# A change to a kernel

A Trainium2 kernel in Tile for eight cores. Each change is traced through the code before it is run; then its result is given, and at the end why.

## The inputs

From the reference program:

~~~python
kernel_name = 'mk_rec_standalone_d1_rec_r8_6b3016'
~~~

The reference program's inputs, by name, type and shape, before any split over the cores:

~~~text
r_x: bfloat16 [512, 40, 64]
L0_rec_Wq0: bfloat16 [128, 64]
L0_rec_Wk0: bfloat16 [128, 64]
L0_rec_Wv0: bfloat16 [128, 64]
L0_rec_Wr0: bfloat16 [128, 64]
L0_rec_lnw0: bfloat16 [128]
L0_rec_lnb0: bfloat16 [128]
L0_rec_Wq1: bfloat16 [128, 128]
L0_rec_Wk1: bfloat16 [128, 128]
L0_rec_Wv1: bfloat16 [128, 128]
L0_rec_Wr1: bfloat16 [128, 128]
L0_rec_lnw1: bfloat16 [128]
L0_rec_lnb1: bfloat16 [128]
L0_rec_Wq2: bfloat16 [128, 128]
L0_rec_Wk2: bfloat16 [128, 128]
L0_rec_Wv2: bfloat16 [128, 128]
L0_rec_Wr2: bfloat16 [128, 128]
L0_rec_lnw2: bfloat16 [128]
L0_rec_lnb2: bfloat16 [128]
L0_rec_Wf: bfloat16 [1, 5120]
L0_rec_bf: bfloat16 [1]
~~~

## The kernel

This version passes the check below. Lines that stand in the diff are not repeated here, as marked.

~~~python
import concourse.bass as bass
from concourse import mybir
FP = mybir.dt.float32
BF = mybir.dt.bfloat16
U32 = mybir.dt.uint32
AF = mybir.ActivationFunctionType
OP = mybir.AluOpType
ET = mybir.EngineType
P0 = "L0_rec_"
B, F, E = 64, 40, 64
CHUNKS = [(9 * i, 3, 3) for i in range(7)] + [(63, 1, 1)]
NBLK = 22
EPS = 1e-5
def input_shard_spec():
    return {"r_x": (("core_a", "core_b", "hbm"), None, None)}
def kernel(tc, ins, outs):
    nc = tc.nc
    x = ins["r_x"]
    out = outs[0]
    xt = x[:, :, :].rearrange("b f i -> (b f) i")
    nchunk = len(CHUNKS)
    with (
        tc.sbuf_pool(name="const", bufs=1) as cp,
        tc.sbuf_pool(name="work", bufs=1) as wp,
        tc.psum_pool(name="ps", bufs=6) as ps,
        tc.psum_pool(name="ps2", bufs=1) as ps2,
        tc.manual_schedule(engines={ET.PE, ET.DVE, ET.Activation, ET.Pool, ET.SP}),
    ):
        w0 = cp.tile([128, 4, E], BF, name="w0")
        wn = cp.tile([128, 2, 4, 128], BF, name="wn")
        lnrow = cp.tile([128, 128], BF, name="lnrow")
# ... lines 32 to 54 stand in the diff
        warm = cp.tile([128, 512], BF, name="warm")
        nc.vector.memset(warm[:].bitcast(U32), 0)
        identf = cp.tile([128, 128], FP, name="identf")
        nc.gpsimd.affine_select(
            out=identf[:], in_=onesf[:], pattern=[[1, 128]], compare_op=OP.is_equal,
# ... lines 60 to 66 stand in the diff
        mk0 = cp.tile([128, 3], FP, name="mk0")
# ... lines 68 to 74 stand in the diff
            qT.append(wp.tile([128, nb * bs], BF, name=f"qT{c}"))
            hT.append(wp.tile([128, nb * bs + 8], BF, name=f"hT{c}"))
            vt.append(wp.tile([128, nb, 2, 65], BF, name=f"vt{c}"))
            ec.append(wp.tile([bs, 2, nb * 40], BF, name=f"ec{c}"))
            Ex.append(wp.tile([bs, 2 * nb * bs + 8], BF, name=f"Ex{c}"))
# ... lines 80 to 86 stand in the diff
            b0, nb, bpb = CHUNKS[c]
            bs = bpb * 40
            eng.memset(kx[c][:].bitcast(U32), 0)
            eng.memset(vt[c][:, :, :, 64:65], 1.0)
        def init_small(c, eng):
            b0, nb, bpb = CHUNKS[c]
            bs = bpb * 40
            eng.memset(hT[c][:, nb * bs :].bitcast(U32), 0)
# ... lines 95 to 226 stand in the diff
            if bpb == 1:
                dst, s = full, src
# ... lines 229 to 243 stand in the diff
            for i in range(nb):
                for b in range(bpb):
                    for hh in range(2):
                        r = slice(64 * hh, 64 * hh + 64)
                        o = (i * bpb + b) * bs
                        nc.tensor.matmul(
                            S[0:M, hh, i * 40 : i * 40 + 40],
                            kx[c][r, o : o + M],
# ... lines 252 to 269 stand in the diff
            for i in range(nb):
                for hh in range(2):
                    m = hh * nb + i
# ... lines 273 to 286 stand in the diff
            py = T["py", c] = ps.tile([128, n], FP, tag="g", name=f"py{l}_{c}")
            wr = W0T[:, 1, :] if l == 0 else W[l][0][:, 3, :]
            for i in range(nb):
                nc.tensor.matmul(
                    py[:, i * bs : i * bs + bs], tmp[c][:, i, :], ident[0:bs, 0:bs],
# ... lines 292 to 312 stand in the diff
            for i in range(nb):
                nc.tensor.matmul(st[0:M, i, 0:1], yT[c][:, i * bs : i * bs + M], meanc[:], start=True, stop=True)
                nc.tensor.matmul(st[0:M, i, 1:2], sq[c][:, i * bs : i * bs + M], meanc[:], start=True, stop=True)
            if l == 2:
# ... lines 317 to 403 stand in the diff
            in1=mask[0:120, :].unsqueeze(1).broadcast_to([120, NBLK, 3]), op=OP.mult,
        )
        pz = ps.tile([1, NBLK * 3], FP, tag="g", name="pz")
        nc.tensor.matmul(pz[:], onesf[0:120, 0:1], dm[:].rearrange("p n b -> p (n b)"), start=True, stop=True)
        ex = cp.tile([1, B], FP, name="ex")
        nc.scalar.activation(ex[:], pz[:, 0:B], AF.Exp, scale=-1.0, bias=W[3][1][:])
        e1 = cp.tile([1, B], FP, name="e1")
        nc.vector.tensor_scalar(out=e1[:], in0=ex[:], scalar1=1.0, scalar2=None, op0=OP.add)
        mine = cp.tile([1, B], BF, name="mine")
        with nc.allow_low_precision(reason="the output is bfloat16"):
            nc.vector.reciprocal(out=mine[:], in_=e1[:])
        every = cp.tile([1, 8, B], BF, name="every")
        with tc.collective(replica_groups=[list(range(8))], shared_outs=[every[:]], sems=1) as cc:
            (recv,) = cc.sems
            inc = cc.remote_dma_broadcast_einops(every[:], mine[:], remote_sem=recv, repeat="R p f -> S p R f")
            cc.wait_inc(recv, inc, acquire=[every[:]])
        nc.sync.dma_start(out=out[:, :].rearrange("n o -> o n"), in_=every[:].rearrange("p r f -> p (r f)"))
~~~

## The check

Each version is built for the chip and then run in the instruction-level simulator with its race detector on. The run must end, and the outputs must be finite and agree with the reference within bounds. A version can fail by a data race, a semaphore race, a deadlock, NaN or inf, wrong values, a read of memory that it has not written, or a refusal by the build. The simulator fills memory that was never written with NaN and refuses most reads of bytes that still belong to an earlier tile. Tile gives a tile its slot at its first write; tiles of one tag take their slots in the order in which the code first writes them, while other ready work may be reordered; a deadlock over slots is found when the kernel is built. The race detector takes semaphore waits and drains, with what follows from them, as order. Queue order serves between TensorE's matmuls and transposes, except in the row-tile case below; on another engine it does not order a compute instruction's write after an earlier compute instruction's read, whatever the distance. It also counts as data races, when nothing orders them, two engines on one PSUM bank and 32-partition quadrant, reads included; two matmuls from different row tiles of one tiling mode into one bank and quadrant; and two Pool instructions in which different Q7 cores both read or both write the same 16 partitions, the cores being counted from each operand's start partition. A wait on an engine's compute instruction covers its earlier compute instructions. Most reads of SBUF or PSUM bytes last written under another tensor's name are refused, padding included.

## Change 1, to the kernel above

~~~diff
--- before.py
+++ after.py
@@ -32,23 +32,24 @@
         wf = cp.tile([F, 128], BF, name="wf")
         bfs = cp.tile([1, 1], BF, name="bfs")
         xa = [wp.tile([120, n, 3, E], BF, name=f"xa{i}") for i, n in enumerate((1, 3, 3))]
-        x7 = wp.tile([40, 1, 1, E], BF, name="x7")
+        x7 = wp.tile([40, 1, E], BF, name="x7")
+        XG = [(0, 0), (1, 0), (1, 1), (1, 2), (2, 0), (2, 1), (2, 2)]
         def xdma(eng, i, c0, n):
-            eng.dma_start(
-                out=xa[i][:],
-                in_=xt[c0 * 360 : (c0 + n) * 360, :].rearrange("(c p k) i -> p c k i", p=120, k=3),
-            )
+            src = xt[c0 * 360 : (c0 + n) * 360, :].rearrange("(c p k) i -> p c k i", p=120, k=3)
+            eng.dma_start(out=xa[i][:], in_=src)
         xdma(nc.sync, 0, 0, 1)
         nc.scalar.dma_start(out=w0[:, 0, :], in_=ins[f"{P0}Wq0"][:, :])
-        nc.sync.dma_start(out=w0[:, 1, :], in_=ins[f"{P0}Wk0"][:, :])
-        nc.scalar.dma_start(out=w0[:, 2, :], in_=ins[f"{P0}Wv0"][:, :])
+        nc.scalar.dma_start(out=w0[:, 1, :], in_=ins[f"{P0}Wk0"][:, :])
+        nc.sync.dma_start(out=w0[:, 2, :], in_=ins[f"{P0}Wv0"][:, :])
+        nc.sync.dma_start(out=w0[:, 3, :], in_=ins[f"{P0}Wr0"][:, :])
         xdma(nc.sync, 1, 1, 3)
-        nc.sync.dma_start(out=w0[:, 3, :], in_=ins[f"{P0}Wr0"][:, :])
         xdma(nc.sync, 2, 4, 3)
-        nc.sync.dma_start(out=x7[:, 0, 0, :], in_=xt[2520:2560, :])
-        for l in (1, 2):
-            for i, n in enumerate("qkvr"):
-                nc.sync.dma_start(out=wn[:, l - 1, i, :], in_=ins[f"{P0}W{n}{l}"][:, :])
+        for i, n in enumerate("qkvr"):
+            nc.sync.dma_start(out=wn[:, 0, i, :], in_=ins[f"{P0}W{n}1"][:, :])
+        nc.sync.dma_start(out=x7[:, 0, :], in_=xt[2520:2560, :])
+        XREADY = [2300, 5000, 5000, 5000, 6000, 6000, 6000, 9500]
+        WREADY = {1: 8500, 2: 16000}
+        LNREADY = 13000
         nc.scalar.preload_act_table_set("natural_log_exp_and_others")
         onesf = cp.tile([128, 128], FP, name="onesf")
         nc.vector.memset(onesf[:], 1.0)
@@ -60,7 +61,7 @@
             fill=0.0, base=0, channel_multiplier=-1,
         )
         pwm = ps.tile([128, 512], FP, tag="g", name="pwm")
-        for i in range(8):
+        for i in range(5):
             nc.tensor.matmul(pwm[:], warm[:, 0:128], warm[:], start=True, stop=True)
         ident = cp.tile([128, 128], BF, name="ident")
         nc.vector.tensor_copy(out=ident[:], in_=identf[:])
@@ -68,7 +69,7 @@
         nc.gpsimd.affine_select(out=mk0[:], in_=onesf[:, 0:3], pattern=[[-40, 3]], compare_op=OP.is_ge, fill=0.0, base=0, channel_multiplier=1)
         mask = cp.tile([128, 3], FP, name="mask")
         nc.gpsimd.affine_select(out=mask[:], in_=mk0[:], pattern=[[40, 3]], compare_op=OP.is_ge, fill=0.0, base=39, channel_multiplier=-1)
-        kx, qT, hT, vt, ec, Ex, tmp, yT, sq, rs = ([] for _ in range(10))
+        kx, qT, hT, vt, ec, Ex, tmp, yT, sq = ([] for _ in range(9))
         for c, (b0, nb, bpb) in enumerate(CHUNKS):
             bs = bpb * 40
             kx.append(wp.tile([128, nb * bpb * bs + 8], BF, name=f"kx{c}"))
@@ -80,7 +81,6 @@
             tmp.append(wp.tile([bs, nb, 128], BF, name=f"tmp{c}"))
             yT.append(wp.tile([128, nb * bs + 8], BF, name=f"yT{c}"))
             sq.append(wp.tile([128, nb * bs + 8], BF, name=f"sq{c}"))
-            rs.append(wp.tile([bs, 128], BF, name=f"rs{c}"))
         W0T = cp.tile([128, 2, 128], BF, name="W0T")
         L0 = cp.tile([128, 128], BF, name="L0")
         def init_chunk(c, eng):
@@ -95,132 +95,144 @@
             eng.memset(Ex[c][:, 2 * nb * bs :].bitcast(U32), 0)
             eng.memset(yT[c][:, nb * bs :].bitcast(U32), 0)
             eng.memset(sq[c][:, nb * bs :].bitcast(U32), 0)
-            eng.memset(rs[c][:].bitcast(U32), 0)
         nc.vector.memset(W0T[64:128].bitcast(U32), 0)
         nc.vector.memset(L0[64:128].bitcast(U32), 0)
         init_chunk(0, nc.gpsimd)
         init_chunk(1, nc.gpsimd)
-        init_small(0, nc.vector)
-        init_small(1, nc.vector)
+        for c in range(nchunk):
+            init_small(c, nc.vector)
         nc.gpsimd.memset(lnrow[:].bitcast(U32), 0)
         for c in range(2, nchunk):
             init_chunk(c, nc.gpsimd)
         for l in range(3):
             nc.sync.dma_start(out=lnrow[2 * l : 2 * l + 1, :], in_=ins[f"{P0}lnw{l}"][:].rearrange("(o d) -> o d", o=1))
             nc.sync.dma_start(out=lnrow[2 * l + 1 : 2 * l + 2, :], in_=ins[f"{P0}lnb{l}"][:].rearrange("(o d) -> o d", o=1))
+        for i, n in enumerate("qkvr"):
+            nc.sync.dma_start(out=wn[:, 1, i, :], in_=ins[f"{P0}W{n}2"][:, :])
         nc.sync.dma_start(out=wf[:], in_=ins[f"{P0}Wf"][:, :].rearrange("o (f d) -> (o f) d", d=128))
         nc.sync.dma_start(out=bfs[:], in_=ins[f"{P0}bf"][:].rearrange("(o d) -> o d", o=1))
         cen = cp.tile([128, 128], BF, name="cen")
         onesc = cp.tile([128, 1], BF, name="onesc")
         meanc = cp.tile([128, 1], BF, name="meanc")
-        sel = cp.tile([128, 3, 128], BF, name="sel")
-        def prep0():
+        T = {}
+        def prep0_pl():
+            pl = T["pl"] = ps.tile([64, 2, 64], FP, tag="g", name="pl")
             for h in range(2):
-                pl = ps.tile([64, 64], FP, tag="g", name=f"pl{h}")
-                nc.tensor.matmul(pl[:], w0[64 * h : 64 * h + 64, 0, :], w0[64 * h : 64 * h + 64, 1, :], start=True, stop=True)
-                nc.scalar.activation(L0[0:64, 64 * h : 64 * h + 64], pl[:], AF.Identity)
-            pt = ps.tile([64, 2, 128], BF, tag="g", name="pw0")
+                nc.tensor.matmul(pl[:, h, :], w0[64 * h : 64 * h + 64, 0, :], w0[64 * h : 64 * h + 64, 1, :], start=True, stop=True)
+        def cpy(eng, dst, src):
+            if eng == "Act":
+                nc.scalar.activation(dst, src, AF.Identity)
+            else:
+                nc.vector.tensor_copy(out=dst, in_=src)
+        def prep0_pl_ev(eng):
+            cpy(eng, L0[0:64].rearrange("p (h d) -> p h d", h=2), T["pl"][:])
+        def prep0_pw():
+            pt = T["pw0"] = ps.tile([64, 2, 128], BF, tag="g", name="pw0")
             for i in range(2):
                 nc.tensor.transpose(pt[:, i, :], w0[:, 2 + i, :], ident[:])
-            nc.scalar.activation(W0T[0:64], pt[:], AF.Identity)
+        def prep0_pw_ev(eng):
+            cpy(eng, W0T[0:64], T["pw0"][:])
         def prep_const():
             nc.vector.tensor_scalar(out=cen[:], in0=identf[:], scalar1=-1.0 / 128, scalar2=None, op0=OP.add)
             nc.vector.memset(onesc[:], 1.0)
             nc.vector.memset(meanc[:], 1.0 / 128)
-            nc.vector.tensor_copy(out=sel[:], in_=identf[:, 0:3].unsqueeze(2).broadcast_to([128, 3, 128]))
-        def prep_common():
-            pln = ps.tile([128, 128], BF, tag="g", name="pln")
+        lnf = cp.tile([128, 6], FP, name="lnf")
+        lnb = cp.tile([128, 6], BF, name="lnb")
+        def prep_ln_pe():
+            pln = T["pln"] = ps.tile([128, 128], BF, tag="g", name="pln")
             nc.tensor.transpose(pln[:], lnrow[:], ident[:])
-            lnf = cp.tile([128, 6], FP, name="lnf")
-            nc.vector.tensor_copy(out=lnf[:], in_=pln[:, 0:6])
-            lnb = cp.tile([128, 6], BF, name="lnb")
-            nc.vector.tensor_copy(out=lnb[:], in_=pln[:, 0:6])
-            return lnf, lnb
-        def prep_a(l, lnf):
-            pw = ps.tile([128, 4, 128], BF, tag="g", name=f"pw{l}")
+        def prep_ln_ev():
+            nc.vector.tensor_copy(out=lnf[:], in_=T["pln"][:, 0:6])
+            nc.vector.tensor_copy(out=lnb[:], in_=T["pln"][:, 0:6])
+        def prep_w_pe(l):
+            pw = T["pw", l] = ps.tile([128, 4, 128], BF, tag="g", name=f"pw{l}")
             for i in range(4):
                 nc.tensor.transpose(pw[:, i, :], wn[:, l - 1, i, :], ident[:])
-            wl = cp.tile([128, 4, 128], BF, name=f"wl{l}")
-            nc.vector.tensor_scalar(out=wl[:], in0=pw[:], scalar1=lnf[:, 2 * l - 2 : 2 * l - 1], scalar2=None, op0=OP.mult)
-            wr = cp.tile([128, 4, 128], BF, name=f"wr{l}")
-            nc.vector.tensor_copy(out=wr[:], in_=pw[:])
-            return wl, wr
-        def prep_b(l, wl, wr, lnb):
-            pc = ps.tile([128, 4, 128], FP, tag="g", name=f"pc{l}")
-            nc.tensor.matmul(pc[:], cen[:], wl[:], start=True, stop=True)
-            WT = cp.tile([128, 4, 128], BF, name=f"WT{l}")
-            nc.vector.tensor_copy(out=WT[:], in_=pc[:])
-            pb = ps.tile([128, 2], FP, tag="g", name=f"pb{l}")
+        def prep_wl(l):
+            wl = T["wl", l] = cp.tile([128, 4, 128], BF, name=f"wl{l}")
+            nc.vector.tensor_scalar(out=wl[:], in0=T["pw", l][:], scalar1=lnf[:, 2 * l - 2 : 2 * l - 1], scalar2=None, op0=OP.mult)
+            wr = T["wr", l] = cp.tile([128, 4, 128], BF, name=f"wr{l}")
+            nc.vector.tensor_copy(out=wr[:], in_=T["pw", l][:])
+        def prep_wc(l):
+            pc = T["pc", l] = ps.tile([128, 4, 128], FP, tag="g", name=f"pc{l}")
+            nc.tensor.matmul(pc[:], cen[:], T["wl", l][:], start=True, stop=True)
+        def prep_wt(eng, l):
+            W[l] = [cp.tile([128, 4, 128], BF, name=f"WT{l}"), cp.tile([128, 1], FP, name=f"bq{l}"), cp.tile([128, 1], FP, name=f"br{l}")]
+            cpy(eng, W[l][0][:], T["pc", l][:])
+        def prep_pb(l):
+            pb = T["pb", l] = ps.tile([128, 2], FP, tag="g", name=f"pb{l}")
+            wr = T["wr", l]
             bcol = lnb[:, 2 * l - 1 : 2 * l]
             nc.tensor.matmul(pb[:, 0:1], wr[:, 0, :], bcol, start=True, stop=True)
             nc.tensor.matmul(pb[:, 1:2], wr[:, 2, :], bcol, start=True, stop=False)
             nc.tensor.matmul(pb[:, 1:2], wr[:, 3, :], bcol, start=False, stop=True)
-            bq = cp.tile([128, 1], FP, name=f"bq{l}")
-            nc.vector.tensor_scalar(out=bq[:], in0=pb[:, 0:1], scalar1=0.125, scalar2=None, op0=OP.mult)
-            br = cp.tile([128, 1], FP, name=f"br{l}")
-            nc.vector.tensor_copy(out=br[:], in_=pb[:, 1:2])
-            return WT, bq, br
-        def prep_final(lnf, lnb):
-            pf = ps.tile([128, F], BF, tag="g", name="pf")
+        def prep_bias(l):
+            nc.vector.tensor_scalar(out=W[l][1][:], in0=T["pb", l][:, 0:1], scalar1=0.125, scalar2=None, op0=OP.mult)
+            nc.vector.tensor_copy(out=W[l][2][:], in_=T["pb", l][:, 1:2])
+        def prep_f_pe():
+            pf = T["pf"] = ps.tile([128, F], BF, tag="g", name="pf")
             nc.tensor.transpose(pf[:], wf[:], ident[0:F, 0:F])
-            gl = cp.tile([128, F], BF, name="gl")
-            nc.vector.tensor_scalar(out=gl[:], in0=pf[:], scalar1=lnf[:, 4:5], scalar2=None, op0=OP.mult)
-            wfT = cp.tile([128, F], BF, name="wfT")
-            nc.vector.tensor_copy(out=wfT[:], in_=pf[:])
-            pg = ps.tile([128, F], FP, tag="g", name="pg")
-            nc.tensor.matmul(pg[:], cen[:], gl[:], start=True, stop=True)
+        def prep_f_ev():
+            gl = T["gl"] = cp.tile([128, F], BF, name="gl")
+            nc.vector.tensor_scalar(out=gl[:], in0=T["pf"][:], scalar1=lnf[:, 4:5], scalar2=None, op0=OP.mult)
+            wfT = T["wfT"] = cp.tile([128, F], BF, name="wfT")
+            nc.vector.tensor_copy(out=wfT[:], in_=T["pf"][:])
+        def prep_f_pg():
+            pg = T["pg"] = ps.tile([128, 2 * F], FP, tag="g", name="pg")
+            nc.tensor.matmul(pg[:, 0:F], cen[:], T["gl"][:], start=True, stop=True)
+            nc.tensor.matmul(pg[0:1, F : 2 * F], lnb[:, 5:6], T["wfT"][:], start=True, stop=True)
+        def prep_f_G():
             G = cp.tile([128, F], BF, name="G")
-            nc.vector.tensor_copy(out=G[:], in_=pg[:])
-            pk = ps.tile([1, F], FP, tag="g", name="pk")
-            nc.tensor.matmul(pk[:], lnb[:, 5:6], wfT[:], start=True, stop=True)
+            nc.vector.tensor_copy(out=G[:], in_=T["pg"][:, 0:F])
             ks = cp.tile([1, 1], FP, name="ks")
-            nc.vector.tensor_reduce(out=ks[:], in_=pk[:], axis=mybir.AxisListType.X, op=OP.add)
+            nc.vector.tensor_reduce(out=ks[:], in_=T["pg"][0:1, F : 2 * F], axis=mybir.AxisListType.X, op=OP.add)
             nb_ = cp.tile([1, 1], FP, name="nb_")
             nc.vector.tensor_scalar(out=nb_[:], in0=ks[:], scalar1=bfs[:], scalar2=-1.0, op0=OP.add, op1=OP.mult)
-            return G, nb_
+            W[3] = [G, nb_]
         Drs = cp.tile([120, NBLK], FP, name="Drs")
         nc.vector.memset(Drs[:, NBLK - 1 : NBLK], 0.0)
+        RL = cp.tile([120, 3, 2 * NBLK], FP, name="RL")
+        nc.vector.memset(RL[:, :, 2 * NBLK - 2 :], 1.0)
         W = {}
-        T = {}
-        def load_x(c):
+        def xt_pe(c):
             b0, nb, bpb = CHUNKS[c]
             p, k = (120, 3) if c < 7 else (40, 1)
-            if c == 7:
-                src = x7[:, 0]
-            else:
-                i, j = (0, 0) if c == 0 else ((1, c - 1) if c < 4 else (2, c - 4))
-                src = xa[i][:, j]
-            xd = wp.tile([p, k, 2, E], BF, name=f"xd{c}")
-            nc.vector.tensor_copy(out=xd[:], in_=src.unsqueeze(2).broadcast_to([p, k, 2, E]))
-            px = ps.tile([128, k, p], BF, tag="g", name=f"px{c}")
+            src = x7[:] if c == 7 else xa[XG[c][0]][:, XG[c][1]]
+            px = T["px", c] = ps.tile([128, k, p], BF, tag="g", name=f"px{c}")
             for kk in range(k):
-                nc.tensor.transpose(px[:, kk, :], xd[:, kk, :, :].rearrange("p d i -> p (d i)"), ident[0:p, 0:p])
-            nc.vector.tensor_copy(
-                out=hT[c][:, 0 : p * k].rearrange("q (p k) -> q p k", k=k),
-                in_=px[:].rearrange("q k p -> q p k"),
-            )
+                for d in range(2):
+                    nc.tensor.transpose(px[64 * d : 64 * d + 64, kk, :], src[:, kk, :], ident[0:p, 0:p])
+        def xt_ev(eng, c):
+            p, k = (120, 3) if c < 7 else (40, 1)
+            dst = hT[c][:, 0 : p * k].rearrange("q (p k) -> q k p", k=k)
+            if eng == "Act":
+                nc.scalar.activation(dst, T["px", c][:], AF.Identity)
+            else:
+                nc.vector.tensor_copy(out=dst, in_=T["px", c][:])
         def geo(c):
             b0, nb, bpb = CHUNKS[c]
             bs = bpb * 40
             return nb, bpb, bs, nb * bs, (128 if bpb == 3 else 40)
-        def A_pe(l, c):
-            nb, bpb, bs, n, M = geo(c)
-            h = hT[c]
+        def A_pq(l, c):
+            nb, bpb, bs, n, M = geo(c)
             pq = T["pq", c] = ps.tile([128, n], FP, tag="g", name=f"pq{l}_{c}")
-            nc.tensor.matmul(pq[:], L0[:] if l == 0 else W[l][0][:, 0, :], h[:, 0:n], start=True, stop=True)
-            if l > 0:
-                pk = T["pk", c] = ps.tile([128, n], FP, tag="g", name=f"pk{l}_{c}")
-                nc.tensor.matmul(pk[:], W[l][0][:, 1, :], h[:, 0:n], start=True, stop=True)
+            nc.tensor.matmul(pq[:], L0[:] if l == 0 else W[l][0][:, 0, :], hT[c][:, 0:n], start=True, stop=True)
+        def A_pk(l, c):
+            nb, bpb, bs, n, M = geo(c)
+            pk = T["pk", c] = ps.tile([128, n], FP, tag="g", name=f"pk{l}_{c}")
+            nc.tensor.matmul(pk[:], W[l][0][:, 1, :], hT[c][:, 0:n], start=True, stop=True)
+        def A_pv(l, c):
+            nb, bpb, bs, n, M = geo(c)
             pv = T["pv", c] = ps.tile([128, nb, 128], FP, tag="g", name=f"pv{l}_{c}")
             wv = W0T[:, 0, :] if l == 0 else W[l][0][:, 2, :]
             for i in range(nb):
-                nc.tensor.matmul(pv[0:M, i, :], h[:, i * bs : i * bs + M], wv, start=True, stop=True)
-        def A_q(l, c):
+                nc.tensor.matmul(pv[0:M, i, :], hT[c][:, i * bs : i * bs + M], wv, start=True, stop=True)
+        def A_q(eng, l, c):
             if l == 0:
                 nc.scalar.activation(qT[c][:], T["pq", c][:], AF.Identity, scale=0.125)
             else:
                 nc.scalar.activation(qT[c][:], T["pq", c][:], AF.Identity, bias=W[l][1][:], scale=0.125)
-        def A_k(l, c):
+        def A_k(eng, l, c):
             nb, bpb, bs, n, M = geo(c)
             src = hT[c][:, 0:n] if l == 0 else T["pk", c][:]
             full = kx[c][:, 0 : nb * bpb * bs]
@@ -229,15 +241,20 @@
             else:
                 dst = bass.AP(full.tensor, full.offset, [list(full.ap[0]), [360, nb], [160, 3], [1, 40]])
                 s = src.rearrange("p (n b j) -> p n b j", b=3, j=40)
-            if l == 0:
+            if eng == "Act":
+                nc.scalar.activation(dst, s, AF.Identity)
+            elif eng == "DVE":
                 nc.vector.tensor_copy(out=dst, in_=s)
             else:
+                nc.gpsimd.tensor_scalar(out=dst, in0=s, scalar1=1.0, scalar2=None, op0=OP.mult)
+        def A_v(eng, l, c):
+            nb, bpb, bs, n, M = geo(c)
+            dst = vt[c][0:bs, :, :, 0:64]
+            s = T["pv", c][0:bs].rearrange("p n (h d) -> p n h d", h=2)
+            if eng == "Act":
                 nc.scalar.activation(dst, s, AF.Identity)
-        def A_v(l, c):
-            nb, bpb, bs, n, M = geo(c)
-            nc.vector.tensor_copy(
-                out=vt[c][0:bs, :, :, 0:64], in_=T["pv", c][0:bs].rearrange("p n (h d) -> p n h d", h=2)
-            )
+            else:
+                nc.vector.tensor_copy(out=dst, in_=s)
         def B_pe(l, c):
             nb, bpb, bs, n, M = geo(c)
             S = T["S", c] = ps2.tile([128, 2, 512], FP, tag="S", name=f"S{l}_{c}")
@@ -252,18 +269,18 @@
                             qT[c][r, i * bs + b * 40 : i * bs + b * 40 + 40],
                             start=(b == 0), stop=(b == bpb - 1),
                         )
-        def B_exp(l, c):
+        def B_exp(eng, l, c):
             nb, bpb, bs, n, M = geo(c)
             nc.scalar.activation(ec[c][:], T["S", c][0:bs, :, 0 : nb * 40], AF.Exp)
-        def B_ex(l, c):
+        def B_ex(b, eng, l, c):
             nb, bpb, bs, n, M = geo(c)
             ev = ec[c][:].rearrange("p h (n j) -> p (h n) j", j=40)
             Ev = Ex[c][:, 0 : 2 * n].rearrange("p (m q) -> p m q", q=bs)
-            for b in range(bpb):
-                nc.gpsimd.tensor_scalar(
-                    out=Ev[:, :, b * 40 : b * 40 + 40], in0=ev, scalar1=mask[0:bs, b : b + 1],
-                    scalar2=1.0, op0=OP.mult, op1=OP.mult,
-                )
+            e = nc.gpsimd if eng == "Pool" else nc.vector
+            e.tensor_scalar(
+                out=Ev[:, :, b * 40 : b * 40 + 40], in0=ev, scalar1=mask[0:bs, b : b + 1],
+                scalar2=1.0, op0=OP.mult, op1=OP.mult,
+            )
         def C_pe(l, c):
             nb, bpb, bs, n, M = geo(c)
             O = T["O", c] = ps.tile([128, nb, 2, 65], FP, tag="g", name=f"O{l}_{c}")
@@ -273,14 +290,19 @@
                     nc.tensor.matmul(
                         O[0:M, i, hh, :], Ex[c][:, m * bs : m * bs + M], vt[c][0:bs, i, hh, :], start=True, stop=True,
                     )
-        def C_dve(l, c):
-            nb, bpb, bs, n, M = geo(c)
-            rl = wp.tile([bs, nb * 2], FP, tag=f"rl{c}", name=f"rl{l}_{c}")
+        def rl_of(l, c):
+            nb, bpb, bs, n, M = geo(c)
+            return RL[0:bs, l, 6 * c : 6 * c + 2 * nb]
+        def C_rl(eng, l, c):
+            nb, bpb, bs, n, M = geo(c)
             ov = T["O", c][0:bs].rearrange("p n h d -> p (n h) d")
-            nc.vector.reciprocal(out=rl[:], in_=ov[:, :, 64])
+            nc.vector.reciprocal(out=rl_of(l, c), in_=ov[:, :, 64])
+        def C_tmp(eng, l, c):
+            nb, bpb, bs, n, M = geo(c)
+            ov = T["O", c][0:bs].rearrange("p n h d -> p (n h) d")
             nc.vector.tensor_tensor(
                 out=tmp[c][:].rearrange("p n (h d) -> p (n h) d", h=2), in0=ov[:, :, 0:64],
-                in1=rl[:].unsqueeze(2).broadcast_to([bs, 2 * nb, 64]), op=OP.mult,
+                in1=rl_of(l, c).unsqueeze(2).broadcast_to([bs, 2 * nb, 64]), op=OP.mult,
             )
         def D_pe(l, c):
             nb, bpb, bs, n, M = geo(c)
@@ -292,21 +314,32 @@
                     start=(i == 0), stop=False, skip_group_check=True,
                 )
             nc.tensor.matmul(py[:], wr, hT[c][:, 0:n], start=False, stop=True, skip_group_check=True)
-        def D_relu(l, c):
-            nb, bpb, bs, n, M = geo(c)
-            if l == 0:
+        def D_relu(eng, l, c):
+            nb, bpb, bs, n, M = geo(c)
+            if eng == "DVE":
+                if l == 0:
+                    nc.vector.tensor_scalar(out=yT[c][:, 0:n], in0=T["py", c][:], scalar1=0.0, scalar2=None, op0=OP.max)
+                else:
+                    nc.vector.tensor_scalar(out=yT[c][:, 0:n], in0=T["py", c][:], scalar1=W[l][2][:], scalar2=0.0, op0=OP.add, op1=OP.max)
+            elif l == 0:
                 nc.scalar.activation(yT[c][:, 0:n], T["py", c][:], AF.Relu)
             else:
                 nc.scalar.activation(yT[c][:, 0:n], T["py", c][:], AF.Relu, bias=W[l][2][:])
-        def D_sq(l, c):
-            nb, bpb, bs, n, M = geo(c)
-            nc.vector.tensor_tensor(out=sq[c][:, 0:n], in0=yT[c][:, 0:n], in1=yT[c][:, 0:n], op=OP.mult)
-            if l == 2:
-                yg = T["yg", c] = wp.tile([128, n], BF, name=f"yg{c}")
-                nc.vector.tensor_tensor(
-                    out=yg[:].rearrange("p (b j) -> p b j", j=40), in0=yT[c][:, 0:n].rearrange("p (b j) -> p b j", j=40),
-                    in1=W[3][0][:].unsqueeze(1).broadcast_to([128, n // 40, 40]), op=OP.mult,
-                )
+        def D_sq(eng, l, c):
+            nb, bpb, bs, n, M = geo(c)
+            if eng == "Act":
+                nc.scalar.activation(sq[c][:, 0:n], yT[c][:, 0:n], AF.Square)
+            else:
+                e = nc.gpsimd if eng == "Pool" else nc.vector
+                e.tensor_tensor(out=sq[c][:, 0:n], in0=yT[c][:, 0:n], in1=yT[c][:, 0:n], op=OP.mult)
+        def D_yg(eng, l, c):
+            nb, bpb, bs, n, M = geo(c)
+            yg = T["yg", c] = wp.tile([128, n], BF, name=f"yg{c}")
+            e = nc.gpsimd if eng == "Pool" else nc.vector
+            e.tensor_tensor(
+                out=yg[:].rearrange("p (b j) -> p b j", j=40), in0=yT[c][:, 0:n].rearrange("p (b j) -> p b j", j=40),
+                in1=W[3][0][:].unsqueeze(1).broadcast_to([128, n // 40, 40]), op=OP.mult,
+            )
         def E_pe(l, c):
             nb, bpb, bs, n, M = geo(c)
             st = T["st", c] = ps.tile([128, nb, 3], FP, tag="g", name=f"st{l}_{c}")
@@ -317,87 +350,187 @@
                 yg = T["yg", c]
                 for i in range(nb):
                     nc.tensor.matmul(st[0:bs, i, 2:3], yg[:, i * bs : i * bs + bs], onesc[:], start=True, stop=True)
-        def E_m2(l, c):
+        def E_m2(eng, l, c):
             nb, bpb, bs, n, M = geo(c)
             m2 = T["m2", c] = wp.tile([bs, nb], FP, tag=f"m2{c}", name=f"m2{l}_{c}")
             nc.scalar.activation(m2[:], T["st", c][0:bs, :, 0], AF.Square)
-        def E_var(l, c):
-            nb, bpb, bs, n, M = geo(c)
-            var = wp.tile([bs, nb], FP, tag=f"var{c}", name=f"var{l}_{c}")
+        def E_var(eng, l, c):
+            nb, bpb, bs, n, M = geo(c)
+            var = T["var", c] = wp.tile([bs, nb], FP, tag=f"var{c}", name=f"var{l}_{c}")
             nc.vector.tensor_tensor(out=var[:], in0=T["st", c][0:bs, :, 1], in1=T["m2", c][:], op=OP.subtract)
+        def E_ve(eng, l, c):
+            nb, bpb, bs, n, M = geo(c)
             ve = T["ve", c] = wp.tile([bs, nb], FP, tag=f"ve{c}", name=f"ve{l}_{c}")
-            nc.vector.tensor_scalar(out=ve[:], in0=var[:], scalar1=0.0, scalar2=EPS, op0=OP.max, op1=OP.add)
-        def E_rs(l, c):
-            nb, bpb, bs, n, M = geo(c)
-            ln = wp.tile([bs, nb], FP, tag=f"ln{c}", name=f"ln{l}_{c}")
+            nc.vector.tensor_scalar(out=ve[:], in0=T["var", c][:], scalar1=0.0, scalar2=EPS, op0=OP.max, op1=OP.add)
+        def E_ln(eng, l, c):
+            nb, bpb, bs, n, M = geo(c)
+            ln = T["ln", c] = wp.tile([bs, nb], FP, tag=f"ln{c}", name=f"ln{l}_{c}")
             nc.scalar.activation(ln[:], T["ve", c][:], AF.Ln)
-            if l < 2:
-                nc.scalar.activation(rs[c][:, 0:nb], ln[:], AF.Exp, scale=-0.5)
-            else:
-                rf = T["rf", c] = wp.tile([bs, nb], FP, tag=f"rf{c}", name=f"rf{c}")
-                nc.scalar.activation(rf[:], ln[:], AF.Exp, scale=-0.5)
-        def F_pr(l, c):
-            nb, bpb, bs, n, M = geo(c)
-            if l < 2:
-                pr = T["pr", c] = ps.tile([128, bs], BF, tag="g", name=f"pr{l}_{c}")
-                nc.tensor.transpose(pr[:], rs[c][:], ident[0:bs, 0:bs])
-        def F_rT(l, c):
-            nb, bpb, bs, n, M = geo(c)
-            if l < 2:
-                rT = T["rT", c] = wp.tile([128, bs], BF, tag=f"rT{c}", name=f"rT{l}_{c}")
-                nc.vector.tensor_copy(out=rT[:], in_=T["pr", c][:])
+        def E_rs(eng, l, c):
+            nb, bpb, bs, n, M = geo(c)
+            r = T["rs", c] = wp.tile([bs, nb], FP if l == 2 else BF, tag=f"rs{c}_{l // 2}", name=f"rs{l}_{c}")
+            nc.scalar.activation(r[:], T["ln", c][:], AF.Exp, scale=-0.5)
         def F_pbc(l, c):
             nb, bpb, bs, n, M = geo(c)
-            if l < 2:
-                pbc = T["pbc", c] = ps.tile([128, n], FP, tag="g", name=f"pbc{l}_{c}")
-                for i in range(nb):
-                    nc.tensor.matmul(pbc[:, i * bs : i * bs + bs], sel[:, i, :], T["rT", c][:], start=True, stop=True)
-        def F_h(l, c):
-            nb, bpb, bs, n, M = geo(c)
-            if l < 2:
-                nc.vector.tensor_tensor(out=hT[c][:, 0:n], in0=yT[c][:, 0:n], in1=T["pbc", c][:], op=OP.mult)
-            else:
-                k0 = 3 * c
-                nc.vector.tensor_tensor(out=Drs[0:bs, k0 : k0 + nb], in0=T["st", c][0:bs, :, 2], in1=T["rf", c][:], op=OP.mult)
-        units = [(l, c) for l in range(3) for c in range(nchunk)]
-        PIPE = [
-            (F_pr, 6), (F_rT, 6),
-            (D_pe, 4), (D_relu, 4),
-            (C_pe, 3), (C_dve, 3),
-            (F_pbc, 6), (F_h, 6),
-            (D_sq, 4),
-            (B_pe, 1), (B_exp, 1), (B_ex, 1),
-            (E_pe, 5), (E_m2, 5), (E_var, 5),
-            (A_pe, 0), (A_q, 0),
-            (E_rs, 5),
-            (A_k, 0), (A_v, 0),
-        ]
-        load_x(0)
-        prep0()
-        load_x(1)
-        prep_const()
-        lnf = lnb = None
-        tw = {}
-        for t in range(len(units) + 6):
-            for f, s in PIPE:
-                u = t - s
-                if 0 <= u < len(units):
-                    f(*units[u])
-            if t + 2 < nchunk:
-                load_x(t + 2)
-                init_small(t + 2, nc.vector)
-            if t == 4:
-                lnf, lnb = prep_common()
-            if t == 5:
-                tw[1] = prep_a(1, lnf)
-            if t == 6:
-                W[1] = prep_b(1, *tw[1], lnb)
-            if t == 9:
-                tw[2] = prep_a(2, lnf)
-            if t == 10:
-                W[2] = prep_b(2, *tw[2], lnb)
-            if t == 11:
-                W[3] = prep_final(lnf, lnb)
+            pbc = T["pbc", c] = ps.tile([128, n], FP, tag="g", name=f"pbc{l}_{c}")
+            for i in range(nb):
+                nc.tensor.matmul(
+                    pbc[:, i * bs : i * bs + bs], T["rs", c][:, i : i + 1].broadcast_to([bs, 128]), ident[0:bs, 0:bs],
+                    start=True, stop=True,
+                )
+        def F_h(eng, l, c):
+            nb, bpb, bs, n, M = geo(c)
+            nc.vector.tensor_tensor(out=hT[c][:, 0:n], in0=yT[c][:, 0:n], in1=T["pbc", c][:], op=OP.mult)
+        def F_d(eng, l, c):
+            nb, bpb, bs, n, M = geo(c)
+            k0 = 3 * c
+            nc.vector.tensor_tensor(out=Drs[0:bs, k0 : k0 + nb], in0=T["st", c][0:bs, :, 2], in1=T["rs", c][:], op=OP.mult)
+        ops = []
+        def op(fn, eng, deps=(), prio=0.0, alloc=None, frees=(), ready=0.0):
+            ops.append(dict(fn=fn, eng=eng, deps=[d for d in deps if d is not None], prio=prio, alloc=alloc, frees=list(frees), ready=ready))
+            return len(ops) - 1
+        PEC = 1 / 2.0
+        X = {}
+        for c in range(nchunk):
+            nb, bpb, bs, n, M = geo(c)
+            X["xt", c] = op(lambda c=c: xt_pe(c), {"PE": 60 + n * PEC}, prio=c - 1.5, alloc="g", ready=XREADY[c])
+            X["h", -1, c] = op(lambda e, c=c: xt_ev(e, c), {"Act": 50 + n * 0.84, "DVE": 65 + n * 1.04}, [X["xt", c]], prio=c - 1.5, frees=[X["xt", c]])
+        p0 = [op(lambda: prep0_pl(), {"PE": 150}, prio=-2, alloc="g", ready=3500)]
+        p0.append(op(lambda e: prep0_pl_ev(e), {"Act": 160, "DVE": 200}, [p0[0]], prio=-2, frees=[p0[0]]))
+        p0.append(op(lambda: prep0_pw(), {"PE": 150}, prio=-2, alloc="g", ready=4000))
+        p0.append(op(lambda e: prep0_pw_ev(e), {"Act": 264, "DVE": 330}, [p0[2]], prio=-2, frees=[p0[2]]))
+        WD = {0: ([p0[1], p0[3]])}
+        c0 = op(lambda e: prep_const(), {"DVE": 640}, prio=1, ready=5000)
+        ln0 = op(lambda: prep_ln_pe(), {"PE": 80}, prio=3, alloc="g", ready=LNREADY)
+        ln1 = op(lambda e: prep_ln_ev(), {"DVE": 150}, [ln0], prio=3, frees=[ln0])
+        for l in (1, 2):
+            pp = 2.0 + 4 * (l - 1)
+            a0 = op(lambda l=l: prep_w_pe(l), {"PE": 4 * 64}, [ln1], prio=pp, alloc="g", ready=WREADY[l])
+            a1 = op(lambda e, l=l: prep_wl(l), {"DVE": 660}, [a0, ln1], prio=pp, frees=[a0])
+            a2 = op(lambda l=l: prep_wc(l), {"PE": 260}, [a1, c0], prio=pp, alloc="g")
+            a3 = op(lambda e, l=l: prep_wt(e, l), {"DVE": 598, "Act": 480}, [a2], prio=pp, frees=[a2])
+            a4 = op(lambda l=l: prep_pb(l), {"PE": 110}, [a1], prio=pp, alloc="g")
+            a5 = op(lambda e, l=l: prep_bias(l), {"DVE": 140}, [a4], prio=pp, frees=[a4])
+            WD[l] = [a3, a5]
+        f0 = op(lambda: prep_f_pe(), {"PE": 50}, [ln1], prio=10, alloc="g", ready=LNREADY)
+        f1 = op(lambda e: prep_f_ev(), {"DVE": 230}, [f0], prio=10, frees=[f0])
+        f2 = op(lambda: prep_f_pg(), {"PE": 60}, [f1, c0], prio=10, alloc="g")
+        f3 = op(lambda e: prep_f_G(), {"DVE": 350}, [f2], prio=10, frees=[f2])
+        WD[3] = [f3]
+        for l in range(3):
+            for c in range(nchunk):
+                nb, bpb, bs, n, M = geo(c)
+                P = l * nchunk + c
+                k = n / 360
+                u = (l, c)
+                def S(fn):
+                    return lambda fn=fn, l=l, c=c: fn(l, c)
+                def V(fn):
+                    return lambda e, fn=fn, l=l, c=c: fn(e, l, c)
+                hin = X["h", l - 1, c]
+                wd = WD[l]
+                bias = 93 if l else 0
+                aq = op(S(A_pq), {"PE": 20 + n * PEC}, [hin, *wd], P, "g")
+                eq = op(V(A_q), {"Act": 50 + n * 0.84 + bias}, [aq], P, frees=[aq])
+                if l:
+                    ak = op(S(A_pk), {"PE": 20 + n * PEC}, [hin, *wd], P, "g")
+                    ek = op(V(A_k), {"Act": 50 + n * 0.84, "DVE": 65 + n * 1.04}, [ak], P, frees=[ak])
+                else:
+                    ek = op(V(A_k), {"Pool": 230 + n * 0.84, "DVE": 70 + n * 0.52}, [hin], P)
+                av = op(S(A_pv), {"PE": 20 + nb * 128 * PEC}, [hin, *wd], P + 0.1, "g")
+                ev = op(V(A_v), {"Act": 50 + nb * 128 * 0.84, "DVE": 65 + nb * 128 * 1.04}, [av], P + 0.1, frees=[av])
+                bp = op(S(B_pe), {"PE": 20 + nb * bpb * 2 * 25}, [eq, ek], P, "S")
+                be = op(V(B_exp), {"Act": 50 + nb * 80 * 0.84}, [bp], P, frees=[bp])
+                bx = [
+                    op(lambda e, l=l, c=c, b=b: B_ex(b, e, l, c), {"Pool": 230 + nb * 80 * 0.84, "DVE": 125 + nb * 80 * 0.27}, [be], P)
+                    for b in range(bpb)
+                ]
+                cp_ = op(S(C_pe), {"PE": 20 + nb * 130 * PEC}, [*bx, ev], P, "g")
+                cr = op(V(C_rl), {"DVE": 102}, [cp_], P)
+                ct = op(V(C_tmp), {"DVE": 70 + nb * 128 * 1.04}, [cr], P, frees=[cp_])
+                dp = op(S(D_pe), {"PE": 20 + 2 * n * PEC}, [ct], P, "g")
+                dr = op(V(D_relu), {"Act": 50 + n * 0.84 + bias, "DVE": 65 + n * 1.04 + (60 if l else 0)}, [dp], P, frees=[dp])
+                ds = op(V(D_sq), {"DVE": 68 + n * 0.52, "Act": 93 + n * 0.84, "Pool": 230 + n * 2.3}, [dr], P)
+                dg = op(V(D_yg), {"DVE": 68 + n * 0.52, "Pool": 230 + n * 2.3}, [dr, *WD[3]], P) if l == 2 else None
+                ep = op(S(E_pe), {"PE": 20 + nb * (3 if l == 2 else 2) * 27}, [dr, ds, dg], P, "g")
+                em = op(V(E_m2), {"Act": 53}, [ep], P)
+                ew = op(V(E_var), {"DVE": 72}, [em], P, frees=([ep] if l < 2 else []))
+                ee = op(V(E_ve), {"DVE": 70}, [ew], P)
+                el = op(V(E_ln), {"Act": 96}, [ee], P)
+                er = op(V(E_rs), {"Act": 96}, [el], P)
+                if l < 2:
+                    fp = op(S(F_pbc), {"PE": 20 + n * PEC}, [er], P, "g")
+                    X["h", l, c] = op(V(F_h), {"DVE": 65 + n * 1.04}, [fp], P, frees=[fp])
+                else:
+                    op(V(F_d), {"DVE": 70}, [er], P, frees=[ep])
+        def schedule():
+            rings = {"g": [0.0] * 6, "S": [0.0]}
+            cnt = {"g": 0, "S": 0}
+            slot = {}
+            free = {"PE": 0.0, "DVE": 0.0, "Act": 0.0, "Pool": 0.0}
+            fin, start, where = {}, {}, {}
+            nd = [len(o["deps"]) for o in ops]
+            users = [[] for _ in ops]
+            for i, o in enumerate(ops):
+                for d in o["deps"]:
+                    users[d].append(i)
+            avail = {i for i in range(len(ops)) if nd[i] == 0}
+            INF = 1e18
+            while avail:
+                best = None
+                for i in avail:
+                    o = ops[i]
+                    r = o["ready"]
+                    for d in o["deps"]:
+                        r = max(r, fin[d] + (190 if "PE" in ops[d]["eng"] else 130))
+                    if o["alloc"]:
+                        ring = rings[o["alloc"]]
+                        s = ring[cnt[o["alloc"]] % len(ring)]
+                        if s >= INF:
+                            continue
+                        r = max(r, s + 130)
+                    for e, d in o["eng"].items():
+                        st = max(r, free[e])
+                        key = (st + (d if len(o["eng"]) > 1 else min(o["eng"].values())) * 0, st)
+                        cand = (max(st, 0.0), o["prio"], d, i, e, st)
+                        if best is None or rank(cand) < rank(best):
+                            best = cand
+                _, _, d, i, e, st = best
+                o = ops[i]
+                r0 = o["ready"]
+                for dd in o["deps"]:
+                    r0 = max(r0, fin[dd] + (190 if "PE" in ops[dd]["eng"] else 130))
+                if len(o["eng"]) > 1:
+                    fe = min(o["eng"], key=lambda q: max(r0, free[q]) + o["eng"][q])
+                    e, d = fe, o["eng"][fe]
+                    st = max(r0, free[e])
+                avail.discard(i)
+                start[i], fin[i], where[i] = st, st + d, e
+                free[e] = st + d
+                if o["alloc"]:
+                    a = o["alloc"]
+                    slot[i] = (a, cnt[a] % len(rings[a]))
+                    rings[a][slot[i][1]] = INF
+                    cnt[a] += 1
+                for f in o["frees"]:
+                    a, s = slot[f]
+                    rings[a][s] = fin[i]
+                for w in users[i]:
+                    nd[w] -= 1
+                    if nd[w] == 0:
+                        avail.add(w)
+            return start, fin, where
+        def rank(cand):
+            return (cand[0], cand[1], cand[3])
+        start, fin, where = schedule()
+        order = sorted(range(len(ops)), key=lambda i: (start[i], i))
+        assert len(order) == len(ops)
+        for i in order:
+            o = ops[i]
+            if where[i] == "PE":
+                o["fn"]()
+            else:
+                o["fn"](where[i])
         dm = cp.tile([120, NBLK, 3], FP, name="dm")
         nc.vector.tensor_tensor(
             out=dm[:], in0=Drs[:].unsqueeze(2).broadcast_to([120, NBLK, 3]),
~~~

### Trace

1. The diff, hunk by hunk.
   - Loads: `x7` becomes [40, 1, E], DMA queues and order change, and XREADY/WREADY/LNREADY appear as Python constants.
   - Warm-up matmuls fall from 8 to 5. The `rs` list goes, with its memset. `init_small` now runs for all chunks up front.
   - `prep0` splits into four functions. `pl` becomes one PSUM tile [64, 2, 64] under tag "g", in place of two tiles `pl0` and `pl1`.
   - `sel` goes. `lnf` and `lnb` move out. `pg` becomes [128, 2F] and also holds the former `pk`.
   - `load_x` becomes `xt_pe`/`xt_ev`: two 64-column transposes per kk, with no doubled `xd`.
   - Stage functions gain an engine argument. `RL` replaces the `rl` tiles, and per-layer `rs` tiles feed `F_pbc` with a broadcast weight operand.
   - PIPE gives way to `ops`, `schedule()` and an emission loop sorted by start.

2. `x7` and the transposes. For c=7, `src = x7[:]` is [40, 1, 64], so `src[:, 0, :]` is [40, 64]. For c=2, XG gives (1, 1), and `xa[1][:, 1]` is [120, 3, 64]. The output `px[64 * d : 64 * d + 64, kk, :]` is 64 partitions by 120 (or 40) bf16. Do the two d values collide? Both read from partition 0, so the row position is the same; only the column position (0 or 64) differs, and they write disjoint quadrants. The Trainium skill's PSUM page says a bf16 transpose writes pairs as words. Each run starts at kk × 240 bytes and has even length 120 (or 40), so the pairs are aligned words. This closes.

3. `xt_ev`: `dst` is [128, k, p] with p stepping k elements, and `px` is [128, k, p]. Shapes match. Element p·k+kk of `hT` is the same mapping as before. Only Act and DVE read PSUM here.

4. `prep0_pl`. Lines: `pl = T["pl"] = ps.tile([64, 2, 64], FP, tag="g", name="pl")` and, for h in 0, 1, `nc.tensor.matmul(pl[:, h, :], w0[64 * h : 64 * h + 64, 0, :], w0[64 * h : 64 * h + 64, 1, :], start=True, stop=True)`.
   - h=0: operands on partitions 0–63, K=64, M=64, output partitions 0–63, columns 0–63 (bytes 0–255).
   - h=1: operands on partitions 64–127, K=64, M=64, output partitions 0–63, columns 64–127 (bytes 256–511).
   - The tile takes 512 bytes per partition, so both outputs are in one 2 KiB bank and in quadrants 0 and 1.
   The operand start sets the row tile: 0 for h=0 and 64 for h=1. Both matmuls have the same 64×64 shape, so they are different row tiles of one tiling mode.

5. Does anything order the two? They are adjacent TensorE instructions with nothing between them, and the function is one op with no wait inside. Disjoint columns do not help: the Trainium skill's PSUM page says two TensorE writes from different row tiles of one mode into one bank and quadrant collide, with error 1004 at four or more fp32 columns. Here each has 64. The check counts the pair as a data race and takes queue order between TensorE instructions "except across row tiles". Tile gives two TensorE instructions queue order only and leaves this case to the kernel, which should use one PSUM tile per row tile. The old text did that with `name=f"pl{h}"`, each tile in its own slot and bank, with an evacuation after each. The new text has one tile and one evacuation after both. The suspicion stands.

6. Is the same pattern harmless elsewhere? `B_pe` also uses `r = slice(64 * hh, 64 * hh + 64)`, but writes `S[0:M, hh, ...]` of [128, 2, 512] FP, so hh selects a separate 2 KiB bank. That one closes, and it shows how `pl` differs.

7. `pg`: `pg[:, 0:F]` and `pg[0:1, F : 2 * F]` share a bank, but both use 128 contraction rows from partition 0, so there is one row position. The second `start=True` clears bits only; nothing accumulates afterwards, so the data of the first remains.

8. `F_pbc`: the weights are `T["rs", c][:, i : i + 1].broadcast_to([bs, 128])`, bf16 with step 0, and the moving operand is `ident[0:bs, 0:bs]`. The product at (m, q) is rs[q, i], as wanted. The output is 360 fp32 columns at most, within one bank. `rs` is written by `E_rs` under the same name in full [bs, nb], so the removed memset is not needed.

9. Could the new order deadlock? Only PE ops allocate. `rings["g"]` has 6 entries, matching `bufs=6`. An allocation is scheduled only after the op that frees its slot, whose start is therefore earlier, and PE starts rise strictly. Holders such as `ep` are freed by chains of non-allocating ops (`em`, `ew`, or up to `F_d`), so some op remains ready. `pwm` takes a slot first and only shifts the ring. PSUM is 6 + 2 = 8 banks. No cycle is found.

10. `meanc` is written in `prep_const`, and `E_pe` has no dependency on `c0`. Can `E_pe` be emitted first? `c0` is ready at 5000 with prio 1. The first `aq` cannot start before about 4700, and `eq`, `bp`, `be`, `bx`, `cp_`, `ct`, `dp`, `dr` and `ds` follow with 130–190 between each, which puts the first `ep` thousands of units after 5000. DVE work of lower priority number in that span is small, so `c0` precedes it by the estimate.

11. Pool choices: `A_k` on Pool occurs only for l=0, where `src` is `hT` in SBUF. `B_ex`, `D_sq` and `D_yg` on Pool take SBUF operands too. `RL` is read through `rl_of` only after `C_rl` writes those columns. These are legal.

12. Weighing: the `pl` pair is met early, on every schedule, because both matmuls are inside one op issued back to back. No build rule seen refuses it, and no deadlock or unwritten read was found ahead of it. The forecast is a data race: two row tiles writing one PSUM bank and quadrant in `prep0_pl`.

Verdict before the run: it fails with a data race (chance of passing: 4 in 100).

### Result

The version failed with a data race.

~~~text
concourse.bass_interp.WorkerRaceCondition: Worker process crashed during simulation: 1 (exit code 1), 2 (exit code 1), 3 (exit code 1), 4 (exit code 1), 5 (exit code 1), 6 (exit code 1), 7 (exit code 1), 8 (exit code 1)
Worker 1 raised bass_rust.PsumBankConflict: PSUM bank conflict (core 0): PE WRITE(pl_303) and the earlier PE WRITE(pl_303) both use PSUM bank 1, partitions 0-31, and nothing orders them: the earlier instruction is PE instruction #24 and engine PE is only synchronized with PE instructions through #0. PSUM collision: two Tensor Engine matmuls from different row tiles (stationary operands at SBUF partitions 0 and 64, tiling mode 64x64) write the same PSUM bank quadrant (partitions 0-63 and 0-63) without ordering. The PE array runs different row tiles of one tiling mode concurrently; on trn2 this  [cut]
Prior Instruction I-304 :  PE Matmult wait:S[DMAHW2_88]>=16 out=[dt.float32@pl_303_set:[[128, 64], [1, 64]]] in=[dt.bfloat16@w0_108_set+64:[[256, 64], [1, 64]], dt.bfloat16@w0_108_set:[[256, 64], [1, 64]]] start_tensor_calc=True stop_tensor_calc=True tile_size=(64, 64) tile_position=(0, 0) ldweights=False  layer=timed_kernel
Current Instruction I-305 :  PE Matmult out=[dt.float32@pl_303_set+64:[[128, 64], [1, 64]]] in=[dt.bfloat16@w0_108_set+16448:[[256, 64], [1, 64]], dt.bfloat16@w0_108_set+16384:[[256, 64], [1, 64]]] start_tensor_calc=True stop_tensor_calc=True tile_size=(64, 64) tile_position=(64, 0) ldweights=False  update:S[PE_88]+=2 layer=timed_kernel
Prior Instruction Traceback:
File "kernel.py", line 531, in kernel
o["fn"]()
File "kernel.py", line 398, in <lambda>
p0 = [op(lambda: prep0_pl(), {"PE": 150}, prio=-2, alloc="g", ready=3500)]
File "kernel.py", line 121, in prep0_pl
nc.tensor.matmul(pl[:, h, :], w0[64 * h : 64 * h + 64, 0, :], w0[64 * h : 64 * h + 64, 1
~~~

## Trying a fix

Steps 4 and 5 found this fault: instructions I-304 and I-305 are `prep0_pl`'s h=0 and h=1 matmuls, at row tiles 0 and 64 of mode 64x64, both writing `pl_303` in bank 1, partitions 0-63. Here each row tile gets its own bank.

~~~diff
--- before.py
+++ after.py
@@ -117,7 +117,7 @@
         T = {}
         def prep0_pl():
-            pl = T["pl"] = ps.tile([64, 2, 64], FP, tag="g", name="pl")
+            pl = T["pl"] = ps2.tile([64, 2, 512], FP, tag="S", name="pl")
             for h in range(2):
-                nc.tensor.matmul(pl[:, h, :], w0[64 * h : 64 * h + 64, 0, :], w0[64 * h : 64 * h + 64, 1, :], start=True, stop=True)
+                nc.tensor.matmul(pl[:, h, 0:64], w0[64 * h : 64 * h + 64, 0, :], w0[64 * h : 64 * h + 64, 1, :], start=True, stop=True)
         def cpy(eng, dst, src):
             if eng == "Act":
@@ -126,5 +126,5 @@
                 nc.vector.tensor_copy(out=dst, in_=src)
         def prep0_pl_ev(eng):
-            cpy(eng, L0[0:64].rearrange("p (h d) -> p h d", h=2), T["pl"][:])
+            cpy(eng, L0[0:64].rearrange("p (h d) -> p h d", h=2), T["pl"][:, :, 0:64])
         def prep0_pw():
             pt = T["pw0"] = ps.tile([64, 2, 128], BF, tag="g", name="pw0")
~~~

A step of 512 fp32 puts each h in its own 2 KiB bank, as in `B_pe`. Tag "S" already holds two banks, so PSUM stays at 8. The first `S` tile needs `L0` evacuated anyway, so no slot cycle arises. The model still counts `pl` in ring "g", which keeps the emission order and only frees real slots earlier. A second fault hidden behind this early one remains possible. Chance of passing: 82 in 100.

The patched version passed the check.

The run confirms that separate banks for the two halves of `pl` clear the fault, and the check found no second fault behind it; the patched version was not run on a chip. The patch cures the fault and adds no wait between the matmuls. It gives up exact bookkeeping: `pl` now takes the "S" slot while its op still says `alloc="g"`. The first `B_pe` is safe because it depends on the evacuation through `aq` and `eq`.

## Why change 1 failed

The deciding rule is in the Trainium skill's PSUM page: two row tiles of one tiling mode must not write one bank and quadrant unordered. Before the change, separate tiles in separate banks protected these lines.

The fault is also real on a chip: the page gives error 1004 for this pairing at four or more fp32 columns, and each matmul here writes 64. This kernel on a chip: not run.

The trace in hindsight. The forecast of the trace was right. Steps 4 and 5 decided it and hold. Step 6's contrast with `B_pe` holds too, and the patch borrows that layout.

Step 10 rested on the scheduler's estimated times. `E_pe` still has no dependency on `c0` in the patched version, which passed, so the feared early read of `meanc` does not occur there. That run also ended with the constructs of steps 7, 8 and 11 unchanged. Step 9's slot doubt is settled for both versions: a deadlock over slots is found when the kernel is built, and the failing version reached the simulator, while the patched version, with `pl` under tag "S" and its op still counted in ring "g", ran to its end.

To carry over. When a change merges PSUM tiles, compare the operand start partitions of the TensorE instructions that write the merged tile: different row tiles of one tiling mode whose outputs share a bank and a 32-partition quadrant need separate banks, disjoint quadrants or an ordering, even when their columns are disjoint.
